# A change to a kernel

A Trainium2 kernel in raw Bass. Each change is traced through the code before it is run; then its result is given, and at the end why.

## The inputs

From the reference program:

~~~python
kernel_name = 'mk_perceiver_d4_seqx_r4_c803b6'
~~~

The reference program's inputs, by name, type and shape:

~~~text
x: float32 [2, 256, 256]
ctx_1024: float32 [2, 4096, 256]
L0_xattn_Wk: float32 [256, 256]
L0_xattn_Wv: float32 [256, 256]
L0_xattn_bv: float32 [256]
L0_xattn_Wq: float32 [256, 256]
L0_xattn_bq: float32 [256]
L0_xattn_Wo: float32 [256, 256]
L0_xattn_bo: float32 [256]
L0_attn_Wq: float32 [256, 256]
L0_attn_bq: float32 [256]
L0_attn_Wk: float32 [256, 256]
L0_attn_bk: float32 [256]
L0_attn_Wv: float32 [256, 256]
L0_attn_bv: float32 [256]
L0_attn_dist_emb: float32 [1023, 16]
L0_ffn_w_router: float32 [256, 8]
L0_ffn_w_up: float32 [7, 256, 1024]
L0_ffn_w_gate: float32 [7, 256, 1024]
L0_ffn_w_down: float32 [7, 1024, 256]
L0_ffn_ws_up: float32 [256, 1024]
L0_ffn_ws_gate: float32 [256, 1024]
L0_ffn_ws_down: float32 [1024, 256]
L1_xattn_ln_m_g: float32 [256]
L1_xattn_ln_m_b: float32 [256]
L1_xattn_ln_l_g: float32 [256]
L1_xattn_ln_l_b: float32 [256]
L1_xattn_Wq: float32 [256, 1024]
L1_xattn_Wkv: float32 [256, 2048]
L1_xattn_Wout: float32 [1024, 256]
L1_attn_Wq: float32 [256, 256]
L1_attn_Wk: float32 [256, 256]
L1_attn_Wv: float32 [256, 256]
L1_attn_Wo: float32 [256, 256]
L1_attn_Wbet: float32 [256, 16]
L1_attn_Wf: float32 [256, 16]
L1_attn_norm_w: float32 [256]
L1_ffn_Wg: float32 [256, 8]
L1_ffn_bg: float32 [8]
L1_ffn_W1: float32 [8, 256, 1024]
L1_ffn_b1: float32 [8, 1024]
L1_ffn_W2: float32 [8, 1024, 256]
L1_ffn_b2: float32 [8, 256]
L2_xattn_Wq: float32 [256, 256]
L2_xattn_bq: float32 [256]
L2_xattn_Wk: float32 [256, 256]
L2_xattn_bk: float32 [256]
L2_xattn_Wv: float32 [256, 256]
L2_xattn_bv: float32 [256]
L2_xattn_Wo: float32 [256, 256]
L2_xattn_bo: float32 [256]
L2_attn_ln1_g: float32 [256]
L2_attn_ln1_b: float32 [256]
L2_attn_Wqkv: float32 [256, 768]
L2_attn_bqkv: float32 [768]
L2_attn_Wo: float32 [256, 256]
L2_attn_bo: float32 [256]
L2_attn_ln2_g: float32 [256]
L2_attn_ln2_b: float32 [256]
L2_attn_W1: float32 [256, 1024]
L2_attn_b1: float32 [1024]
L2_attn_W2: float32 [1024, 256]
L2_attn_b2: float32 [256]
L2_ffn_expert_embeddings: float32 [8, 256]
L2_ffn_first_linear: float32 [8, 512, 256]
L2_ffn_second_linear: float32 [8, 256, 512]
L3_xattn_Wq: float32 [256, 256]
L3_xattn_bq: float32 [256]
L3_xattn_Wk: float32 [256, 256]
L3_xattn_bk: float32 [256]
L3_xattn_Wv: float32 [256, 256]
L3_xattn_bv: float32 [256]
L3_xattn_Wo: float32 [256, 256]
L3_xattn_bo: float32 [256]
L3_attn_W_in: float32 [1024, 256]
L3_attn_conv_w: float32 [512, 4]
L3_attn_conv_b: float32 [512]
L3_attn_W_x: float32 [96, 512]
L3_attn_W_dt: float32 [512, 64]
L3_attn_b_dt: float32 [512]
L3_attn_A_log: float32 [512, 16]
L3_attn_D_param: float32 [512]
L3_attn_W_out: float32 [256, 512]
L3_ffn_gate_w: float32 [16, 256]
L3_ffn_ws_in: float32 [256, 256]
L3_ffn_vs_in: float32 [256, 256]
L3_ffn_ws_out: float32 [256, 256]
L3_ffn_e_win: float32 [16, 256, 128]
L3_ffn_e_vin: float32 [16, 256, 128]
L3_ffn_e_wout: float32 [16, 128, 256]
~~~

## The kernel

This version passes the check below. Parts that the changes do not touch are left out, as marked.

~~~python
import itertools
from contextlib import ExitStack, contextmanager
import numpy as np
import concourse.bass as bass
from concourse import mybir
ALU = mybir.AluOpType
ACT = mybir.ActivationFunctionType
F32 = mybir.dt.float32
BF16 = mybir.dt.bfloat16
U32 = mybir.dt.uint32
AX = mybir.AxisListType.X
P = 128
B = 2
S = 256
D = 256
KC = D // P
T = B * S
TT = T // P
# ... lines 19 to 25 stand in the diff
        self.all = sorted(nc.free_semaphores)
        assert self.all == list(range(self.all[0], self.all[0] + len(self.all)))
        self.rows = self.all[0:ROOM], self.all[ROOM:2 * ROOM]
        self.lasting = iter(self.all[2 * ROOM:])
        self.stages = 0
@contextmanager
def stage(nc, *names, repeated=False):
    numbers = NUMBERS["now"]
    row = numbers.rows[numbers.stages % 2]
    numbers.stages += 1
    with ExitStack() as held:
        sems = [held.enter_context(nc.semaphore(n, num=row[i])) for i, n in enumerate(names)]
        with nc.Block(no_gpsimd_drain=True) as block:
            yield (block, *sems)
# ... lines 40 to 50 left out
class Tensors:
# ... lines 52 to 57 left out
    def sb(self, name, shape, dt=F32):
        return self.held.enter_context(self.nc.sbuf_tensor(name, shape, dt))
    def sem(self, name):
        return self.held.enter_context(self.nc.semaphore(name, num=next(NUMBERS["now"].lasting)))
    def ps(self, name, shape, dt=F32):
        return self.held.enter_context(self.nc.psum_tensor(name, shape, dt))
# ... lines 64 to 66 left out
def layer_norm(nc, k, src, dst, name, dstT=None, gain=None, shift=None, eps=1e-5, fetch=None, idle=11):
    with Tensors(nc) as t, stage(nc, name + "_load", name + "_stats", name + "_var", name + "_std", name + "_rstd", name + "_normed",
# ... lines 69 to 75 left out
        if dstT is not None:
            flip = t.ps(name + "_flip", [P, 2, KC, 512])
        if gain is not None:
            gb = t.sb(name + "_gb", [P, 2, KC])
            @block.sync
            def _(sp):
                sp.dma_start(gb[:, 0, :], gain).then_inc(load, 16)
                sp.dma_start(gb[:, 1, :], shift).then_inc(load, 16)
                if fetch is not None:
                    fetch(sp)
        elif fetch is not None:
# ... lines 87 to 105 left out
        def _(pe):
            keep_busy(nc, k, spare[:, :], idle)
            if dstT is not None:
# ... lines 109 to 115 left out
        def _(act):
            act.wait_ge(var_done, TT + 1)
            nc.scalar.activation(std[:, :], std[:, :], ACT.Sqrt).then_inc(std_done, 1)
            if gain is not None:
                act.wait_ge(load, 32)
            if dstT is not None:
                for half in range(2):
                    act.wait_ge(turned, HT * (half + 1))
                    for c in range(KC):
                        o, i = dstT[:, c, half * HT * P:(half + 1) * HT * P], flip[:, half, c, 0:HT * P]
                        if gain is not None:
                            nc.scalar.activation(o, i, ACT.Identity, bias=gb[:, 1, c:c + 1], scale=gb[:, 0, c:c + 1])
                        else:
                            nc.scalar.copy(o, i)
def projection_ahead(t, name, d, w, chunks=KC, bias=None):
    held = Ahead(t, name, 1 + (bias is not None))
    held.w = t.sb(name + "_w", [P, chunks, D])
    held.b = t.sb(name + "_b", [P, D]) if bias is not None else None
    def issue(sp):
        sp.dma_start(held.w[:, :, :], d[w]).then_inc(held.here, 16)
        if bias is not None:
# ... lines 137 to 157 left out
def copy_chunks(nc, act, flip, dst, chunks, turned, copied):
    for c in range(chunks):
        act.wait_ge(turned, c + 1)
        nc.scalar.copy(dst[:, c, :], flip[:, c % 2, :]).then_inc(copied, 1)
# ... lines 162 to 202 left out
def project_residual(nc, k, srcT, w, name, chunks=KC, bias=None, held=None):
    with Tensors(nc) as t, stage(nc, name + "_load", name + "_mm", name + "_sum") as (block, load, mm, summed):
# ... lines 205 to 223 left out
        def _(dve):
            if bias is not None:
                dve.wait_ge(here, loads)
                for i in range(TT):
                    last = nc.vector.tensor_tensor(k.X[:, i, :], k.X[:, i, :], br[:, :], ALU.add)
                last.then_inc(summed, 1)
# ... lines 230 to 233 left out
def context_attention_one_head(nc, k, d):
    KT = CTX // P
    STEPS = KT // 2
    NB = CTX // 512
    NP = QT * NB
# ... lines 239 to 241 left out
    with Tensors(nc) as t:
# ... lines 243 to 251 left out
        cT = t.sb("l0_cT", [P, B, KC, CTX])
# ... lines 253 to 256 left out
        with Tensors(nc) as u:
# ... lines 258 to 266 left out
            def fetch(sp):
# ... lines 268 to 270 left out
                sp.dma_start(cT[:, 0, :, span[0]], d["ctxT"][0][:, :, span[0]]).then_inc(loads[0], 16)
            def fetch_more(sp):
                for x in range(1, 4):
                    sp.dma_start(cT[:, 0, :, span[x]], d["ctxT"][0][:, :, span[x]]).then_inc(loads[x], 16)
# ... lines 275 to 281 left out
            with Tensors(nc) as v, stage(nc, "l0q_mm", "l0q_ev", "l0q_spread", "l0q_vo_mm") as (block, mm, ev, spread, vo_mm):
# ... lines 283 to 312 left out
                def _(act):
# ... lines 314 to 317 left out
                    for m in range(KC):
                        act.wait_ge(mm, KC + m + 1)
                        nc.scalar.copy(QK[:, m, :], ps[:, KC + m, :]).then_inc(ev, 1)
# ... lines 321 to 336 left out
        with Tensors(nc) as u, stage(nc, *["l0_" + n for n in names]) as (block, *sems):
            (casts, peaks, peak_read, diag, scored, exps, averaged, divided, normed, stat, var, root, rooted, norm, turned, copied,
             stored0, stored1) = sems
            stored = (stored0, stored1)
            pk = u.sb("l0_pk", [P, B, QT, NB])
            mx = u.sb("l0_mx", [P, B, QT])
# ... lines 343 to 350 left out
            psm = u.ps("l0_psm", [P, 2, 512])
# ... lines 352 to 355 left out
            def _(sp):
# ... lines 357 to 362 left out
                for x in range(4):
                    sp.wait_ge(loads[x], 16)
                    sp.dma_start(cT[:, 1, :, span[x]], d["ctxT"][1][:, :, span[x]]).then_inc(loads[x], 16)
                for x in range(4):
# ... lines 367 to 369 left out
                    sp.wait_ge(averaged, STEPS // 4 * (x + 1))
# ... lines 371 to 378 left out
            def _(pool):
                pool.wait_ge(peaks, NP)
# ... lines 381 to 384 left out
            def _(pe):
                def peak(b, n):
# ... lines 387 to 391 left out
                    if NP * b + n >= 2:
                        pe.wait_ge(peak_read, NP * b + n - 1)
# ... lines 394 to 397 left out
                def scores(b, s):
# ... lines 399 to 403 left out
                    if a >= 2:
                        pe.wait_ge(exps, a - 1)
# ... lines 406 to 413 left out
                    m.then_inc(scored, 1)
                def average(a):
                    b, s = divmod(a, STEPS)
                    pe.wait_ge(exps, a + 1)
# ... lines 418 to 426 left out
                    m.then_inc(averaged, 1)
                def turn(b, q):
# ... lines 429 to 450 left out
            def _(dve):
                def read(b, n):
                    dve.wait_ge(peaks, NP * b + n + 1)
                    nc.vector.reduce_max(pk[:, b, n % QT, n // QT:n // QT + 1], psm[:, n % 2, :], AX).then_inc(peak_read, 1)
                def diagonal(b):
                    dve.wait_ge(peak_read, NP * (b + 1))
                    nc.vector.reduce_max(mx[:, b, :], pk[:, b, :, :], AX).then_inc(normed, 1)
# ... lines 458 to 483 left out
                def divide(b):
                    dve.wait_ge(averaged, STEPS * (b + 1))
# ... lines 486 to 507 left out
            def _(act):
# ... lines 509 to 516 left out
                for a in range(B * STEPS):
                    b, s = divmod(a, STEPS)
                    act.wait_ge(scored, a + 1)
                    if a >= 2:
                        act.wait_ge(averaged, a - 1)
                    nc.scalar.activation(pr[:, a % 2, :, :], pss[:, a % 2, :, :], ACT.Exp, scale=SCALE).then_inc(exps, 1)
# ... lines 523 to 527 left out
        with Tensors(nc) as u, stage(nc, "l0_o_turned", "l0_o_copied", "l0_o_mm", "l0_o_sum") as (block, turned, copied, mm, summed):
# ... lines 529 to 543 left out
            def _(act):
                for c in range(KC):
                    act.wait_ge(turned, c + 1)
                    nc.scalar.copy(OT[:, c, :], flip[:, c, :]).then_inc(copied, 1)
# ... lines 548 to 554 left out
def linear_T(nc, k, srcT, dstT, w, name, bias=None, out_chunks=KC, in_chunks=KC):
    with Tensors(nc) as t, stage(nc, name + "_load", name + "_mm", name + "_ev") as (block, load, mm, ev):
# ... lines 557 to 576 left out
        def _(act):
            act.wait_ge(load, loads)
            for m in range(out_chunks):
# ... lines 580 to 582 left out
                else:
                    nc.scalar.copy(dstT[:, m, :], ps[:, m % 2, :]).then_inc(ev, 1)
# ... lines 585 to 592 left out
class NarrowContext:
    LAYERS = ("L2x", "L3x")
    CHUNK, CRING, SRING = 512, 4, 3
# ... lines 596 to 608 left out
        self.cT = t.sb("n_cT", [P, self.CRING, KC, self.CHUNK])
# ... lines 610 to 617 left out
def context_share(nc, k, d, cx, first, last, sems):
    (c_here0, c_here1, c_here2, c_here3, mm, read1, read2, read3, v_mm, v_ev, part1, part2, out0, out1, out2, v_out0, v_out1, v_out2) = sems
    c_here, outs, v_outs = (c_here0, c_here1, c_here2, c_here3), (out0, out1, out2), (v_out0, v_out1, v_out2)
    CRING, SRING, CHUNK, PER = cx.CRING, cx.SRING, cx.CHUNK, cx.PER
    mine = cx.PIECES[first:last]
    N = len(mine)
    TILES = KC * N
    def with_values(q):
        return sum(b for b, _, _ in mine[:q])
    class Share:
        turns = TILES + 2
        @staticmethod
        def load(sp, q):
            b, l, j = mine[q]
            if q >= CRING:
                sp.wait_ge(mm, KC * (q - CRING + 1))
                if with_values(q - CRING + 1):
                    sp.wait_ge(v_mm, PER // 2 * with_values(q - CRING + 1))
            sp.dma_start(cx.cT[:, q % CRING, :, :], d["ctxT"][b][:, :, j * CHUNK:(j + 1) * CHUNK]).then_inc(c_here[q % CRING], 16)
# ... lines 637 to 641 left out
        def transfers(sp):
            for q in range(N):
# ... lines 644 to 648 left out
                if b == 1:
                    y = with_values(q)
                    sp.wait_ge(v_ev, PER // 2 * (y + 1))
# ... lines 652 to 663 left out
        def products(pe, weights=()):
            def keys(n):
# ... lines 666 to 673 left out
                for c in range(KC):
                    i = nc.tensor.matmul(cx.psk[:, n % 4, :], cx.w[:, l, 0, c, m * P:(m + 1) * P], cx.cT[:, q % CRING, c, :],
                                         start=(c == 0), stop=(c == KC - 1), skip_group_check=True)
                i.then_inc(mm, 1)
            def values(n):
# ... lines 679 to 681 left out
                if y >= 2:
                    pe.wait_ge(v_ev, y - 1)
                for h in range(2):
                    kt = 2 * r + h
                    for c in range(KC):
                        i = nc.tensor.matmul(cx.psv[:, y % 2, h * D:(h + 1) * D], cx.cT[:, q % CRING, c, kt * P:(kt + 1) * P], cx.w[:, l, 1, c, :],
                                             start=(c == 0), stop=(c == KC - 1))
                i.then_inc(v_mm, 1)
# ... lines 690 to 704 left out
        def reads(act, n):
# ... lines 706 to 710 left out
            if n < TILES:
# ... lines 712 to 715 left out
                if mine[q][0] == 1:
                    y = with_values(q)
                    act.wait_ge(v_mm, PER // 2 * y + r + 1)
                    if r == 0 and y >= SRING:
                        act.wait_ge(v_outs[y % SRING], 16 * (y // SRING))
                    nc.scalar.copy(cx.vst[:, y % SRING, 2 * r:2 * r + 2, :, 0:HD16],
                                   cx.psv[:, (PER // 2 * y + r) % 2, :].rearrange("p (t h e) -> p t h e", t=2, h=NH)).then_inc(v_ev, 1)
# ... lines 723 to 725 left out
                read(n - 2, 2)
    return Share
def narrow_attention(nc, k, d, pre, KPd, Vd, OT):
    hd, UH, NU, VW, RING = HD16, 4, 4, HD16 + 1, 4
    STEPS = CTX // P
    SCALE = float(hd) ** -0.5
    UNITS = B * NU
    NJ = CTX // 512
    NP = UH * QT * NJ
    SLOTS, AHEAD, LATE = 32, 12, 4
    ROW_SLOT = 28
    CHUNK, CRING, SRING = 512, 4, 3
    NCH, PER = CTX // CHUNK, CHUNK // P
    NV = STEPS // 2
# ... lines 740 to 750 stand in the diff
        bias = u.sb(pre + "_b", [P, KC])
        wv = u.sb(pre + "_wv", [P, KC, D])
        cT = u.sb(pre + "_vcT", [P, CRING, KC, CHUNK])
        vst = u.sb(pre + "_vvst", [P, SRING, PER, NH, VW])
        pick_in = u.sb(pre + "_pick_in", [P, 4, P])
        pick = u.sb(pre + "_pick", [P, 4, P], BF16)
        bv = u.sb(pre + "_bv", [P, NU])
        sel = u.sb(pre + "_sel", [P, P])
        qp = u.sb(pre + "_qp", [P, 3, KC, T], BF16)
        QM = u.sb(pre + "_QM", [P, NU, 2, T], BF16)
        QS = u.sb(pre + "_QS", [P, NH, T], BF16)
        KH = u.sb(pre + "_KH", [P, 2, CTX], BF16)
        KS = u.sb(pre + "_KS", [P, 2, UH, CTX], BF16)
        V = u.sb(pre + "_V", [P, 2, STEPS, UH * VW])
# ... lines 765 to 770 stand in the diff
        pso = u.ps(pre + "_pso", [P, 512])
        def where(n):
            return n // NU, n % NU // 2, n % 2
        def peak_of(i):
            return i // (2 * 2 * QT), i // 4 % QT, i // 2 % 2 + 2 * (i % 2)
        def of_slot(n, x):
# ... lines 777 to 782 stand in the diff
                b, c, half = where(n)
                of_half = KPd[b, c][:, 64 * half:64 * half + 64, :].rearrange("x (r h) n -> r x (h n)", h=UH)
                into = KS[:, n % 2, :, :].rearrange("p h n -> p (h n)")
                for x in which:
                    parts = (of_half[:, 0:2], of_half[:, 0:2], of_half[:, 0:3:2])[x]
                    sp.dma_start(into[2 * hd * x:2 * hd * (x + 1)], parts).then_inc(ks_in[n % 2], 16)
            def values(n):
                b, x = divmod(n, NU)
                sp.dma_start(V[:, n % 2, :, :], Vd[b][:, :, x * UH * VW:(x + 1) * UH * VW]).then_inc(v_in[n % 2], 16)
            def leading(n):
                b, c, half = where(n)
                for x in range(2):
                    sp.dma_start(KH[64 * x:64 * x + 64, n % 2, :], KPd[b, c][0][64 * half:64 * half + 64]).then_inc(kh_in[n % 2], 16)
            def context(j):
                if j >= CRING:
                    sp.wait_ge(v_mm, PER // 2 * (j - CRING + 1))
                sp.dma_start(cT[:, j % CRING, :, :], d["ctxT"][0][:, :, j * CHUNK:(j + 1) * CHUNK]).then_inc(c_here[j % CRING], 16)
# ... lines 800 to 808 left out
            for c in range(KC):
                sp.dma_start(qscratch[:, c].rearrange("x p s -> p x s"), qp[:, :, c, :]).then_inc(scratch_out, 16)
            sp.dma_start(bv[:, :], d[pre + "_bvT"]).then_inc(wv_here, 16)
            sp.dma_start(sel[:, :], d["sum_rows"]).then_inc(wv_here, 16)
            sp.wait_ge(scratch_out, 16 * KC)
            for s, part in enumerate(QPART):
                sp.dma_start(QS[s // 2 * 2 * hd + s % 2:(s // 2 + 1) * 2 * hd:2, :, :].rearrange("p (x h) s -> p x h s", h=UH), qscratch[part].rearrange("c (x r h) s -> r (c x) h s", r=hd, h=UH)).then_inc(qs_in, 16)
            for j in range(NCH):
                if j + CRING < NCH:
                    context(j + CRING)
                sp.wait_ge(v_ev, PER // 2 * (j + 1))
# ... lines 820 to 826 left out
            stack(1)
            values(1)
            for n in range(UNITS - 2):
                sp.wait_ge(peak, n + 1)
                leading(n + 2)
                sp.wait_ge(scored, STEPS * (n + 1))
                stack(n + 2)
                sp.wait_ge(averaged, STEPS * (n + 1))
                values(n + 2)
        @block.gpsimd
        def _(pool):
            nc.gpsimd.memset(vst[:, :, :, :, hd:VW], 1.0).then_inc(ones_in, 1)
            pool.wait_ge(ones_in, 1)
            pool.wait_ge(sel_in, 1)
# ... lines 841 to 855 stand in the diff
                if first == 0 and last:
                    pe.wait_ge(kh_in[n % 2], 32 * (n // 2 + 1))
                    if n == 0:
                        pe.wait_ge(masked, 2)
                    elif n < NU:
                        pe.wait_ge(masked, n + 2)
# ... lines 862 to 868 stand in the diff
                y, h = divmod(i, 2)
                if i >= 4 and i % 2:
                    pe.wait_ge(masked_more, (i - 3) // 2)
                elif i >= 4:
                    pe.wait_ge(masked, i // 2 + 1)
                elif i >= 2:
                    pe.wait_ge(masked, i - 1)
                nc.tensor.matmul(pss[:, 2 + i % 2, :], pick[:, 2 * (y % 2) + h, :], qp[:, 0, y // 2, :], start=True, stop=True).then_inc(sel_mm, 1)
            def rows(n):
                pe.wait_ge(peak, n + 1)
                for e in range(2):
                    x = claim()
                    for h in range(2):
                        for qt in range(QT):
                            hq = (2 * e + h) * QT + qt
# ... lines 884 to 890 stand in the diff
                pe.wait_ge(o_copied, n + 1)
                nc.tensor.matmul(psm[:, x % 3, 0:S], sel[:, :], OT[:, y, b * S:(b + 1) * S], start=True, stop=True).then_inc(turn, 1)
            def scores(n, s):
                b = n // NU
                a = n * STEPS + s
                if s == 0:
                    pe.wait_ge(turn_read, rows_out[n])
                    pe.wait_ge(ks_in[n % 2], 16 * 3 * (n // 2 + 1))
                    if n < 2:
                        pe.wait_ge(ones_rows, n + 1)
                if a >= 2:
                    pe.wait_ge(exps, a - 1)
                for h in range(UH):
                    i = nc.tensor.matmul(pss[:, 2 * (a % 2) + h // 2, h % 2 * S:(h % 2 + 1) * S], KS[0:ONE + 1, n % 2, h, s * P:(s + 1) * P],
                                         QS[0:ONE + 1, n % NU * UH + h, b * S:(b + 1) * S], start=True, stop=True)
                i.then_inc(scored, 1)
            def average(n, s):
                a = n * STEPS + s
                pe.wait_ge(exps, a + 1)
                if s == 0:
                    pe.wait_ge(v_in[n % 2], 16 * (n // 2 + 1))
                    if n >= 1:
                        pe.wait_ge(o_copied, n)
                for h in range(UH):
                    i = nc.tensor.matmul(pso[32 * h:32 * h + VW, 0:S], V[:, n % 2, s, h * VW:(h + 1) * VW], pr[:, a % RING, h, :],
                                         start=(s == 0), stop=(s == STEPS - 1), skip_group_check=True)
                i.then_inc(averaged, 1)
            def first_values(n, h):
                j, r = divmod(n, PER // 2)
                if h == 0:
                    if r == 0:
                        pe.wait_ge(c_here[j % CRING], 16 * (j // CRING + 1))
                    if n >= 2:
                        pe.wait_ge(v_ev, n - 1)
                for c in range(KC):
                    kt = 2 * r + h
                    i = nc.tensor.matmul(pss[:, 2 + n % 2, h * D:(h + 1) * D], cT[:, j % CRING, c, kt * P:(kt + 1) * P], wv[:, c, :],
                                         start=(c == 0), stop=(c == KC - 1))
                if h == 1:
                    i.then_inc(v_mm, 1)
            keep_busy(nc, k, psm[:, 2, 0:P], 14)
# ... lines 932 to 937 left out
            for part in range(2):
                for m in range(KC):
                    pe.wait_ge(q_act, KC * part + m + 1)
                    nc.tensor.matmul(pss[:, m, :], k.less[:, :], qp[:, part, m, :], start=False, stop=True,
# ... lines 942 to 945 left out
            for n in range(NV):
                products(0, n * NP // NV, (2 * n + 1) * NP // NV // 2)
                if n == 0:
                    for i in range(2, 2 * NU):
                        picked(i)
                    pe.wait_ge(masked, NU + 1)
                    pe.wait_ge(masked_more, NU - 1)
                    pe.wait_ge(wv_here, 48)
                first_values(n, 0)
                products(0, (2 * n + 1) * NP // NV // 2, (n + 1) * NP // NV)
# ... lines 956 to 958 left out
            products(1, LATE, AHEAD)
            pe.wait_ge(cleared, 1)
            pe.wait_ge(qs_in, 16 * len(QPART))
            pe.wait_ge(v_ev, NV)
            for n in range(UNITS):
                for x in range(SLOTS):
# ... lines 965 to 967 left out
                    if n == UNITS - 1 and x % 4 == 2 and x // 4 < UNITS - 1:
                        denominators(x // 4)
                    if x == ROW_SLOT and n + 1 < UNITS:
                        rows(n + 1)
                    products(*of_slot(n, x))
# ... lines 973 to 975 left out
                    elif x == 0 and n >= 1:
                        average(n - 1, STEPS - 2)
                        average(n - 1, STEPS - 1)
            average(UNITS - 1, STEPS - 2)
            average(UNITS - 1, STEPS - 1)
            denominators(UNITS - 1)
            keep_busy(nc, k, pss[:, 0, 0:P], 10)
        @block.scalar
        def _(act):
            act.wait_ge(w_here, 48)
            for part in range(3):
                for m in range(KC):
                    act.wait_ge((q_mm, part1, part2)[part], m + 1)
                    nc.scalar.activation(qp[:, part, m, :], pss[:, m, :], ACT.Identity, bias=bias[:, m:m + 1]).then_inc(q_act, 1)
            for i in range(3, 2 * NU, 2):
                act.wait_ge(sel_mm, i + 1)
                nc.scalar.copy(QM[:, i // 2, 1, :], pss[:, 3, :]).then_inc(masked_more, 1)
            act.wait_ge(ones_in, 1)
            for n in range(NV):
                j, r = divmod(n, PER // 2)
                act.wait_ge(v_mm, n + 1)
                if r == 0 and j >= SRING:
# ... lines 998 to 1012 stand in the diff
                dve.wait_ge(chain, links[0])
            def written():
                x = taken[0]
                taken[0] += 1
                dve.wait_ge(turn, x + 1)
                return x
            def read_peaks(n, first, last):
# ... lines 1020 to 1033 stand in the diff
                                          psm[ONE:ONE + 1, x % 3, :].rearrange("p (h q) -> p h q", h=2)).then_inc(turn_read, 1)
            def copy_out(n):
                b, y = divmod(n, NU)
                dve.wait_ge(averaged, STEPS * (n + 1))
                nc.vector.tensor_copy(OT[:, y, b * S:(b + 1) * S], pso[:, 0:S]).then_inc(o_copied, 1)
            def normalize(n):
# ... lines 1040 to 1047 stand in the diff
            dve.wait_ge(w_here, 48)
            nc.vector.tensor_copy(pick[:, :, :], pick_in[:, :, :]).then_inc(sel_in, 1)
            for x in range(2):
                dve.wait_ge(sel_mm, x + 1)
                nc.vector.tensor_copy(QM[:, 0, x, :], pss[:, 2 + x, :]).then_inc(masked, 1)
            for i in range(2, 2 * NU, 2):
                dve.wait_ge(sel_mm, i + 1)
                nc.vector.tensor_copy(QM[:, i // 2, 0, :], pss[:, 2, :]).then_inc(masked, 1)
            read_peaks(0, 0, NP)
            read_peaks(1, 0, LATE)
            take_rows(0)
            read_peaks(1, LATE, AHEAD)
            for n in range(UNITS):
                for x in range(SLOTS):
                    if x == 1 and n >= 1:
                        copy_out(n - 1)
                    if n == UNITS - 1 and x % 4 == 2 and x // 4 < UNITS - 1:
                        normalize(x // 4)
                    if x == ROW_SLOT and n + 1 < UNITS:
                        take_rows(n + 1)
                    read_peaks(*of_slot(n, x))
            copy_out(UNITS - 1)
            normalize(UNITS - 1)
# ... lines 1071 to 1097 left out
def latent_attention(nc, k, d, pre, OT):
# ... lines 1099 to 1104 left out
    TILES = NK + NV
    STEPS = KT // 2
# ... lines 1107 to 1109 left out
    names = ("c_load0 c_load1 c_load2 c_load3 latents nt_here wq_load wk_load wv_load q_mm q_ev tile_mm tile_ev k_cast peaks peak_read peak rows row_in "
             "scored exps averaged sum_dve sum_pool den o_done chain").split()
    with Tensors(nc) as t:
        cT = t.sb(pre + "_cT", [P, KC, KEYS])
# ... lines 1114 to 1122 left out
        with nc.Fori(0, B) as b:
            with Tensors(nc) as u, stage(nc, *[pre + "_" + n for n in names], repeated=True) as (block, *sems):
                (c_load0, c_load1, c_load2, c_load3, latents, nt_here, wq_load, wk_load, wv_load, q_mm, q_ev, tile_mm, tile_ev, k_cast, peaks, peak_read, peak, rows, row_in,
                 scored, exps, averaged, sum_dve, sum_pool, den, o_done, chain) = sems
# ... lines 1127 to 1131 left out
                pk = u.sb(pre + "_pk", [P, KC, QT, 2, NB])
                mx = u.sb(pre + "_mx", [P, KC, 4])
# ... lines 1134 to 1137 left out
                psm = u.ps(pre + "_psm", [P, 2, 512])
                pso = u.ps(pre + "_pso", [P, 512])
                pst = u.ps(pre + "_pst", [P, 512])
                def averages_of(n):
                    return pso[:, 0:S] if n == 0 else psm[:, 1, 0:S]
# ... lines 1143 to 1146 left out
                def peak_banks(qt):
                    return psm[:, :, :] if qt == 0 else pss[:, 2:4, :]
                @block.sync
                def _(sp):
                    for g in range(GROUPS):
# ... lines 1152 to 1157 left out
                        if g == 0:
                            for x in range(4):
                                sp.dma_start(cT[:, :, x * CL:(x + 1) * CL], k.normedT[b][:, :, x * CL:(x + 1) * CL]).then_inc(c_loads[x], 16)
# ... lines 1161 to 1164 left out
                def _(pool):
                    nc.gpsimd.tensor_copy(nt[:, :, :], k.NT[:, :, bass.ds(b * S, S)]).then_inc(nt_here, 1)
                    nc.gpsimd.tensor_copy(cT[:, :, CTX:KEYS], k.NT[:, :, bass.ds(b * S, S)]).then_inc(latents, 1)
                    for g in range(GROUPS):
# ... lines 1169 to 1173 left out
                        for a in range(ALL):
                            n, s = divmod(a, STEPS)
                            A, U = ALL * g + a, KC * g + n
                            pool.wait_ge(exps, A + 1)
# ... lines 1178 to 1186 left out
                def _(pe):
# ... lines 1188 to 1198 left out
                    def peak_products(g, first, last):
                        for i in range(first, last):
                            m, j = divmod(i, NB)
                            o, w_ = NQ[j]
                            if i == 0:
                                pe.wait_ge(q_ev, QEV * (g + 1))
                                if g >= 1:
                                    pe.wait_ge(o_done, KC * g)
                                    pe.wait_ge(exps, ALL * g)
# ... lines 1208 to 1216 left out
                    def tile(g, n):
# ... lines 1218 to 1221 left out
                        elif g >= 1:
                            pe.wait_ge(exps, ALL * g - 1)
# ... lines 1224 to 1243 left out
                    def peak_rows(g, m):
                        U = KC * g + m
                        pe.wait_ge(peak, U + 1)
# ... lines 1247 to 1253 left out
                    def scores(g, a):
# ... lines 1255 to 1261 left out
                        if a >= 2:
                            pe.wait_ge(exps, ALL * g + a - 1)
# ... lines 1264 to 1274 left out
                        i.then_inc(scored, 1)
                    def average(g, a):
                        n, s = divmod(a, STEPS)
                        A, U = ALL * g + a, KC * g + n
                        pe.wait_ge(exps, A + 1)
# ... lines 1280 to 1290 left out
                        i.then_inc(averaged, 1)
# ... lines 1292 to 1335 left out
                def _(act):
# ... lines 1337 to 1346 left out
                    for g in range(GROUPS):
                        for n in range(TILES):
                            evict(g, n)
                        for a in range(ALL):
                            A = ALL * g + a
                            act.wait_ge(scored, A + 1)
                            if A >= RING:
                                act.wait_ge(averaged, A - RING + 1)
# ... lines 1355 to 1357 left out
                            nc.scalar.activation(pr[:, A % RING, :, :, :].rearrange("p h e q -> p (h e q)"),
                                                 pss[:, x:x + 2, :].rearrange("p h n -> p (h n)"), ACT.Exp, scale=SCALE).then_inc(exps, 1)
                @block.vector
                def _(dve):
                    links = [0]
                    def link(i):
                        links[0] += 1
                        i.then_inc(chain, 1)
                        dve.wait_ge(chain, links[0])
                    def take_queries(g):
                        dve.wait_ge(q_mm, g + 1)
                        for m in range(KC):
                            nc.vector.tensor_copy(Q[:, g % 2, m, :], psm[:, 0, m * S:(m + 1) * S]).then_inc(q_ev, 1)
                            nc.vector.tensor_copy(Qb[:, g % 2, m, :], psm[:, 0, m * S:(m + 1) * S]).then_inc(q_ev, 1)
                    def read_peaks(g, first, last):
                        for i in range(first, last):
                            m, j = divmod(i, NB)
                            for qt in range(QT):
                                n = QT * (PEAKS * g + i) + qt + 1
                                dve.wait_ge(peaks, n)
                                nc.vector.reduce_max(pk[:, m, qt, :, j], peak_banks(qt)[:, :, 0:NQ[j][1]], AX).then_inc(peak_read, 1)
                            if j == NB - 1:
                                dve.wait_ge(peak_read, n)
                                link(nc.vector.reduce_max(mx[:, m, :], pk[:, m, :, :, :].rearrange("p t h j -> p (t h) j"), AX))
                                nc.vector.tensor_scalar(mx[:, m, :], mx[:, m, :], -1.0, None, ALU.mult).then_inc(peak, 1)
# ... lines 1383 to 1387 left out
                    def sum_step(g, a):
                        n, s = divmod(a, STEPS)
                        A, U = ALL * g + a, KC * g + n
                        dve.wait_ge(exps, A + 1)
# ... lines 1392 to 1442 left out
    STEPS = body * chunks
# ... lines 1444 to 1541 left out
def route(nc, k, d, name, E, kind, W, capacity=0, pos=None, loaded=None, held=None):
    K2 = kind in ("capacity_slots", "capacity_tokens")
    with Tensors(nc) as t, stage(nc, name + "_load", name + "_mm", name + "_chain", name + "_act", name + "_shifted", name + "_choices") as (
# ... lines 1545 to 1591 left out
        def _(dve):
            links = [0]
            def link(i):
                links[0] += 1
                i.then_inc(chain, 1)
                dve.wait_ge(chain, links[0])
# ... lines 1598 to 1669 left out
def layer0_ff(nc, k, d):
    E, CH, MT, RING = 8, 8, 10, 3
    PER = CH // 2
    PW = 2 * (2 * KC * P + D)
    SLOTS = MT * P
# ... lines 1675 to 1677 left out
    with Tensors(nc) as t:
# ... lines 1679 to 1705 left out
        with stage(nc, *[name + "_" + n for n in names]) as (block, *sems):
# ... lines 1707 to 1729 left out
            first = t.sb(name + "_first", [P, E])
# ... lines 1731 to 1733 left out
            of_slot = t.sb(name + "_of_slot", [P, TT], U32)
# ... lines 1735 to 1777 left out
            def _(pe):
# ... lines 1779 to 1795 left out
                def turn(j):
# ... lines 1797 to 1876 left out
            def _(dve):
                links = [0]
                def link(i):
                    links[0] += 1
                    i.then_inc(chain, 1)
                    dve.wait_ge(chain, links[0])
# ... lines 1883 to 1958 left out
def layer1_ff(nc, k, d):
    E, CH, CAP = 8, 8, -(-12 * T * 2 // 80)
    CW, TAIL = 160, 32
    RING, PER = 6, CH // 2
# ... lines 1963 to 1966 left out
    with Tensors(nc) as t:
# ... lines 1968 to 1989 left out
        with stage(nc, *[name + "_" + n for n in names]) as (block, *sems):
# ... lines 1991 to 2024 left out
            def _(pe):
# ... lines 2026 to 2053 left out
                def turn(kt):
# ... lines 2055 to 2167 left out
def layer2_ff(nc, k, d):
# ... lines 2169 to 2171 left out
    with Tensors(nc) as t:
# ... lines 2173 to 2191 left out
        with stage(nc, *[name + "_" + n for n in names]) as (block, *sems):
# ... lines 2193 to 2212 left out
            def _(pe):
# ... lines 2214 to 2234 left out
                def turn(kt):
# ... lines 2236 to 2399 left out
def self_attention(nc, k, d, pre, held, qT, kT, V, O, relative):
    hd, HPC, RW = HD16, P // HD16, 3 * P
    N = B * NH
# ... lines 2403 to 2411 left out
    with Tensors(nc) as u:
        names = "masked scaled_keys rel_dve rel_act rel out0 out1 out2 out3 add0 add1 add2 add3 add4 add5 add6 add7 scored summed peak expd turned pT_done av evicted flipped chain scaled added".split()
        with stage(nc, *[pre + "_" + n for n in names]) as (block, *sems):
# ... lines 2415 to 2422 left out
            mx = u.sb(pre + "_mx", [P, N, QT])
# ... lines 2424 to 2481 left out
            def _(pe):
                def turn(n):
# ... lines 2484 to 2510 left out
                def products(p, x):
                    side, i = divmod(x, 2)
# ... lines 2513 to 2575 left out
            def _(dve):
                links = [0]
                def link(i):
                    links[0] += 1
                    i.then_inc(chain, 1)
                    dve.wait_ge(chain, links[0])
# ... lines 2582 to 2597 left out
                def normalize(f):
                    b, _, c, _ = where(4 * f)
                    first = 4 * f % HPC // 2
# ... lines 2601 to 2720 left out
def layer2_self(nc, k, d):
    with Tensors(nc) as t:
# ... lines 2723 to 2730 left out
        with Tensors(nc) as u:
            weights = latent_weights(u, d, "s2")
            tables = attention_tables(u, d, "s2", False)
            turns = rotation_ahead(u, d, "s2r")
# ... lines 2735 to 2801 left out
ROW = 3 * HD16 + C8
def delta_blocks(nc, k, d, heads, gates, packed, own, cx, last):
    NB = GROUP // C8
    NG = S // GROUP
    with Tensors(nc) as t, stage(nc, "b_load", "b_zero", "b_chain", "b_prod", "b_used", "b_done", "b_out", *["bn_" + n for n in cx.SEMS]) as (
# ... lines 2807 to 2814 left out
        X = t.sb("b_X", [P, NB, C8, 2 * HD16])
        kp = t.sb("b_kp", [P, NB, C8, HD16])
        qp = t.sb("b_qp", [P, C8, NB, C8, HD16])
        tmp = t.sb("b_tmp", [P, NB, C8, 2 * HD16])
        pk = t.sb("b_packed", [P, NB, C8 + 1, ROW])
# ... lines 2820 to 2861 left out
        def _(dve):
            links = [0]
            def link(i):
                links[0] += 1
                i.then_inc(chain, 1)
                dve.wait_ge(chain, links[0])
# ... lines 2868 to 3009 left out
def layer1_self(nc, k, d):
    heads = nc.dram_tensor("delta_heads", (3, B, NH, S, HD16), F32, kind="Internal").ap()
    gates = nc.dram_tensor("delta_gates", (2, B, NH, S), F32, kind="Internal").ap()
    with Tensors(nc) as t:
# ... lines 3014 to 3108 left out
        with Tensors(nc) as u, stage(nc, "g_turned", "g_copied", "g_chain", "g_root") as (block, turned, copied, chain, root):
# ... lines 3110 to 3121 left out
            def _(dve):
                links = [0]
                def link(i):
                    links[0] += 1
                    i.then_inc(chain, 1)
                    dve.wait_ge(chain, links[0])
# ... lines 3128 to 3149 left out
def layer3_self(nc, k, d):
    DI, NS, R, KW = 512, 16, 64, 4
# ... lines 3152 to 3154 left out
    with Tensors(nc) as t:
# ... lines 3156 to 3223 left out
        with Tensors(nc) as u, stage(nc, "n_mm", "n_ev", "n_dmm", "n_pre", "n_exp", "n_chain", "n_turned", "n_row", "n_crow") as (
# ... lines 3225 to 3271 left out
            def _(dve):
                links = [0]
                def link(i):
                    links[0] += 1
                    i.then_inc(chain, 1)
                    dve.wait_ge(chain, links[0])
# ... lines 3278 to 3295 left out
        with Tensors(nc) as u, stage(nc, "o_zero", "o_dx", "o_turned", "o_copied_dve", "o_copied_act", "o_diag", "o_abar", "o_bu", "o_scan", "o_prod",
                                     "o_last", "o_sum", "o_skip", "o_chain") as (
                block, zero, dx_done, turned, copied_dve, copied_act, diag, abar, bu_done, scan, prod, last, summed, skip, chain):
            UNITS = 2 * NS
# ... lines 3300 to 3490 left out
~~~

## The check

Each version is built for the chip and then run in the instruction-level simulator with its race detector on. The run must end, and the outputs must be finite and agree with the reference within bounds. A version can fail by a data race, a semaphore race, a deadlock, NaN or inf, wrong values, a read of memory that it has not written, or a refusal by the build. The simulator fills memory that was never written with NaN and refuses most reads of bytes that still belong to an earlier tile. The race detector takes semaphore waits and drains, with what follows from them, as order. Queue order serves between TensorE's matmuls and transposes, except in the row-tile case below; on another engine it does not order a compute instruction's write after an earlier compute instruction's read, whatever the distance. It also counts as data races, when nothing orders them, two engines on one PSUM bank and 32-partition quadrant, reads included; two matmuls from different row tiles of one tiling mode into one bank and quadrant; and two Pool instructions in which different Q7 cores both read or both write the same 16 partitions, the cores being counted from each operand's start partition. A wait on an engine's compute instruction covers its earlier compute instructions. Most reads of SBUF or PSUM bytes last written under another tensor's name are refused, padding included.

## Change 1, to the kernel above

~~~diff
--- before.py
+++ after.py
@@ -19,7 +19,7 @@
 QT = S // P
 CTX = 4096
 NH = 16
-ROOM = 40
+ROOM = 44
 NUMBERS = {}
 class Numbers:
     def __init__(self, nc):
@@ -740,11 +740,12 @@
     KPART = (0, 1, 0, 1, 0, 2)
     QPART = (0, 0, 1, 1, 2, 0)
     ONE = len(KPART) * hd
+    ASIDE, FOLDS = NJ - 1, 3
     names = ("w_here wv_here q_mm q_act part1 part2 sel_mm sel_in masked masked_more scratch_out qs_in kh_in0 kh_in1 ks_in0 ks_in1 v_in0 v_in1 cleared ones_rows ones_in "
-             "c_here0 c_here1 c_here2 c_here3 v_mm v_ev v_out0 v_out1 v_out2 turn turn_read peak scored exps averaged o_copied chain").split()
+             "c_here0 c_here1 c_here2 c_here3 v_mm v_ev v_out0 v_out1 v_out2 turn turn_read aside aside_read folded peak scored exps averaged o_copied chain").split()
     with Tensors(nc) as u, stage(nc, *[pre + "_" + n for n in names]) as (block, *sems):
         (w_here, wv_here, q_mm, q_act, part1, part2, sel_mm, sel_in, masked, masked_more, scratch_out, qs_in, kh_in0, kh_in1, ks_in0, ks_in1, v_in0, v_in1, cleared,
-         ones_rows, ones_in, c_here0, c_here1, c_here2, c_here3, v_mm, v_ev, v_out0, v_out1, v_out2, turn, turn_read, peak, scored, exps, averaged, o_copied, chain) = sems
+         ones_rows, ones_in, c_here0, c_here1, c_here2, c_here3, v_mm, v_ev, v_out0, v_out1, v_out2, turn, turn_read, aside, aside_read, folded, peak, scored, exps, averaged, o_copied, chain) = sems
         kh_in, ks_in, v_in, c_here, v_outs = (kh_in0, kh_in1), (ks_in0, ks_in1), (v_in0, v_in1), (c_here0, c_here1, c_here2, c_here3), (v_out0, v_out1, v_out2)
         qscratch = nc.dram_tensor(pre + "_query_parts", (3, KC, P, T), BF16, kind="Internal").ap()
         w = u.sb(pre + "_w", [P, KC, D])
@@ -765,6 +766,7 @@
         pk = u.sb(pre + "_pk", [P, 2, UH * QT, NJ])
         mx = u.sb(pre + "_mx", [P, 2, UH * QT], BF16)
         pr = u.sb(pre + "_pr", [P, RING, UH, S])
+        side, most = cT[:, 0, :, :], cT[:, 1, :, :]
         rec = pick_in[:, :, :].rearrange("p (n x) q -> p n (x q)", n=2)
         pss = u.ps(pre + "_pss", [P, 4, 512])
         psm = u.ps(pre + "_psm", [P, 3, 512])
@@ -777,6 +779,11 @@
             i = AHEAD + x * NP // SLOTS
             m, i = (n + 1, i) if i < NP else (n + 2, i - NP)
             return (m, i, i + NP // SLOTS) if m < UNITS else (m, 0, 0)
+        def beside(n, i):
+            return n >= 1 and i % 8 == 7 and i // 8 < ASIDE
+        turns = {}
+        def beside_before(n, i):
+            return ASIDE * (n - 1) + i // 8
         @block.sync
         def _(sp):
             def stack(n, which=range(3)):
@@ -841,15 +848,37 @@
             nc.gpsimd.memset(KS[ONE:ONE + 1, 0, :, :], 1.0).then_inc(ones_rows, 1)
             pool.wait_ge(ones_rows, 1)
             nc.gpsimd.memset(KS[ONE:ONE + 1, 1, :, :], 1.0).then_inc(ones_rows, 1)
+            for n in range(1, UNITS):
+                for y in range(ASIDE):
+                    c = ASIDE * (n - 1) + y
+                    pool.wait_ge(aside, c + 1)
+                    if y == 0:
+                        if n >= 3:
+                            pool.wait_ge(peak, n - 1)
+                        i = nc.gpsimd.tensor_copy(most[:, n % 2, :], side[:, c % 2, :])
+                    else:
+                        pool.wait_ge(aside_read, c)
+                        i = nc.gpsimd.tensor_tensor(most[:, n % 2, :], most[:, n % 2, :], side[:, c % 2, :], ALU.max)
+                    i.then_inc(aside_read, 1)
+                pool.wait_ge(aside_read, ASIDE * n)
+                for y in range(FOLDS):
+                    e = 512 >> y + 1
+                    if y:
+                        pool.wait_ge(folded, FOLDS * (n - 1) + y)
+                    nc.gpsimd.tensor_tensor(most[:, n % 2, 0:e], most[:, n % 2, 0:e], most[:, n % 2, e:2 * e], ALU.max).then_inc(folded, 1)
         @block.tensor
         def _(pe):
             taken = [0]
+            by_dve, readers = [0], []
             rows_out = {}
-            def claim():
+            def claim(side_copy=None):
                 x = taken[0]
                 taken[0] += 1
                 if x >= 3:
-                    pe.wait_ge(turn_read, x - 2)
+                    pe.wait_ge(*readers[x - 3])
+                if side_copy is None:
+                    by_dve[0] += 1
+                readers.append((turn_read, by_dve[0]) if side_copy is None else (aside, side_copy + 1))
                 return x
             def products(n, first, last):
                 b, y = divmod(n, NU)
@@ -862,7 +891,8 @@
                         pe.wait_ge(masked_more, n)
                 for i in range(first, last, 2):
                     j, qt, h = peak_of(i)
-                    for r, x in enumerate((claim(), claim())):
+                    for r, x in enumerate((claim(), claim(beside_before(n, i + 1) if beside(n, i + 1) else None))):
+                        turns[n, i + r] = x
                         nc.tensor.matmul(psm[:, x % 3, :], QM[64 * r:64 * r + 64, y, h, b * S + qt * P:b * S + (qt + 1) * P],
                                          KH[64 * r:64 * r + 64, n % 2, j * 512:(j + 1) * 512], start=True, stop=True).then_inc(turn, 1)
             def picked(i):
@@ -884,7 +914,7 @@
                             i = nc.tensor.matmul(psm[ONE:ONE + 1, x % 3, h * S + qt * P:h * S + (qt + 1) * P], mx[:, n % 2, hq:hq + 1],
                                                  k.less[:, :], start=True, stop=True)
                     i.then_inc(turn, 1)
-                rows_out[n] = taken[0]
+                rows_out[n] = by_dve[0]
             def denominators(n):
                 x = claim()
                 b, y = divmod(n, NU)
@@ -998,15 +1028,27 @@
                     act.wait_ge(v_outs[j % SRING], 16 * (j // SRING))
                 nc.scalar.copy(vst[:, j % SRING, 2 * r:2 * r + 2, :, 0:hd],
                                pss[:, 2 + n % 2, :].rearrange("p (t h e) -> p t h e", t=2, h=NH)).then_inc(v_ev, 1)
+            def copy_beside(n, first, last):
+                for i in range(first, last):
+                    if beside(n, i):
+                        c = beside_before(n, i)
+                        act.wait_ge(turn, turns[n, i] + 1)
+                        if c >= 2:
+                            act.wait_ge(aside_read, c - 1)
+                        nc.scalar.copy(side[:, c % 2, :], psm[:, turns[n, i] % 3, :]).then_inc(aside, 1)
+            copy_beside(1, 0, AHEAD)
             for a in range(UNITS * STEPS):
                 act.wait_ge(scored, a + 1)
                 if a >= RING:
                     act.wait_ge(averaged, a - RING + 1)
                 nc.scalar.activation(pr[:, a % RING, :, :].rearrange("p h q -> p (h q)"),
                                      pss[:, 2 * (a % 2):2 * (a % 2) + 2, :].rearrange("p x q -> p (x q)"), ACT.Exp, scale=SCALE).then_inc(exps, 1)
+                if a % 2:
+                    for x in (a % STEPS - 1, a % STEPS):
+                        copy_beside(*of_slot(a // STEPS, x))
         @block.vector
         def _(dve):
-            links, taken = [0], [0]
+            links, taken, reads = [0], [0], [0]
             def link(i):
                 links[0] += 1
                 i.then_inc(chain, 1)
@@ -1020,14 +1062,24 @@
                 for i in range(first, last):
                     j, qt, h = peak_of(i)
                     x = written()
+                    if beside(n, i):
+                        continue
+                    reads[0] += 1
                     nc.vector.reduce_max(pk[:, n % 2, h * QT + qt, j:j + 1], psm[:, x % 3, :], AX).then_inc(turn_read, 1)
-                    if i == NP - 1:
-                        dve.wait_ge(turn_read, x + 1)
+                    if i == NP - 1 and n == 0:
+                        dve.wait_ge(turn_read, reads[0])
                         nc.vector.reduce_max(mx[:, n % 2, :], pk[:, n % 2, :, :], AX).then_inc(peak, 1)
+                    elif i == NP - 1:
+                        dve.wait_ge(turn_read, reads[0])
+                        nc.vector.reduce_max(mx[:, n % 2, 0:UH * QT - 1], pk[:, n % 2, 0:UH * QT - 1, :], AX)
+                        dve.wait_ge(folded, FOLDS * n)
+                        link(nc.vector.reduce_max(pk[:, n % 2, UH * QT - 1, 0:1], most[:, n % 2, 0:64], AX))
+                        nc.vector.reduce_max(mx[:, n % 2, UH * QT - 1:UH * QT], pk[:, n % 2, UH * QT - 1:UH * QT, 0::NJ - 1], AX).then_inc(peak, 1)
             def take_rows(n):
                 b, h0 = n // NU, n % NU * UH
                 for e in range(2):
                     x = written()
+                    reads[0] += 1
                     if n == 0:
                         dve.wait_ge(qs_in, 16 * len(QPART))
                     nc.vector.tensor_copy(QS[ONE:ONE + 1, h0 + 2 * e:h0 + 2 * e + 2, b * S:(b + 1) * S],
@@ -1040,8 +1092,9 @@
                 b, y = divmod(n, NU)
                 part = OT[:, y, b * S:(b + 1) * S]
                 x = written()
+                reads[0] += 1
                 nc.vector.reciprocal(rec[:, n % 2, :], psm[:, x % 3, 0:S]).then_inc(turn_read, 1)
-                dve.wait_ge(turn_read, x + 1)
+                dve.wait_ge(turn_read, reads[0])
                 link(nc.vector.tensor_tensor(rec[:, n % 2, :], part, rec[:, n % 2, :], ALU.mult))
                 nc.vector.tensor_scalar(part, rec[:, n % 2, :], bv[:, y:y + 1], None, ALU.add)
             nc.vector.memset(pso[:, :], 0.0).then_inc(cleared, 1)
~~~

### Trace

1. The diff, in order.
- `ROOM` goes 40 → 44 (semaphore numbers per row).
- Constants `ASIDE = 7` and `FOLDS = 3`; semaphores `aside`, `aside_read`, `folded`.
- `side = cT[:, 0]` and `most = cT[:, 1]`, each [128, 2, 512] F32.
- Helpers `beside`, `turns`, `beside_before`.
- Pool: a running max into `most`, then three folds.
- PE: `claim` waits on the actual reader of the psm bank; `turns` is recorded; `rows_out` counts DVE reads only.
- ACT: `copy_beside` moves psm banks to `side`.
- DVE: skips the `beside` tiles, counts `reads`, and splits the final reduce.

2. Semaphore numbers. The names count 21 in the first string line. The second has 4 c_here, v_mm, v_ev, 3 v_out, turn, turn_read, 3 new, peak, scored, exps, averaged, o_copied, chain, which is 20. Total 41, against 38 before. 41 fits in 44. `lasting` starts 8 numbers later; how many lasting numbers are drawn stands in left-out lines. The unpacking tuple has the same names in the same order.

3. Which tiles are diverted? `peak_of(i)` with i%8 == 7 gives qt = 1, h = 1 + 2 = 3, so row h*QT+qt = 7. `i // 8 < 7` takes j = 0..6; i = 63 (j = 7) stays on DVE and writes pk[7, 7]. `0::NJ - 1` on 8 columns picks 0 and 7: the folded max and the j = 7 max. Columns 1..6 of row 7 are skipped by the stride, and the other reduce reads rows 0:7 only. All eight chunks are covered and no unwritten byte is read.

4. Order of copies. `copy_beside(1, 0, 12)` finds i = 7, c = 0. In the loop, slot x covers i = 12+2x and 13+2x, so i%8 == 7 falls at x = 1, 5, 9, 13, 17, 21 for unit n+1 (c = 1..6 for unit 1). x = 25 holds i = 63, not diverted. x = 29 holds (n+2, 7), c = 7 for unit 2. For n = 6, x = 21 gives c = 48; from x = 26 the range is empty, and n = 7 is empty. Hence c runs 0..48 in order, 49 = 7*7, as Pool's loops expect. All these slots are odd, so ACT visits each after exp a = x.

5. Does PE reuse a psm bank too early? Claim x waits `readers[x - 3]`, the last user of bank x%3. For a DVE tile this is (turn_read, number of DVE claims through it); DVE raises turn_read once per non-diverted peak, row tile or denominator, in claim order. For a diverted tile it is (aside, c+1), and ACT raises aside after reading that very bank. ACT's copy waits `turn, turns[n, i] + 1`. Writes from row tiles 0 and 64 into one bank are thus separated by a completed read. ACT and DVE never share a psm bank, since the handover goes through PE. `turns` is filled in the tensor block, which stands before the scalar block.

6. Can the new DVE wait counts be wrong? At i = 63 `reads[0]` has just been raised for that tile, so the wait covers every pk write, including pk[7, 7]. Row tiles and `normalize` raise it as well. `rows_out[n] = by_dve[0]` counts through the second row tile, matching take_rows. Each wait equals the increments issued so far.

7. Is cT free? ACT reaches its first copy only after `v_mm >= 16`, the last value matmul, and PE had waited on c_here for chunks 4 and 5, the last DMA users of slots 0 and 1. Pool first writes `most` after aside >= 1, which follows from that. Same tensor name and F32 throughout, so neither overlap nor a naming refusal arises.

8. Side ring. ACT writes c from 2 on after `aside_read >= c - 1`, meaning Pool operation c-2 finished; for c = 7 this is operation 5, the last reader of side[1]. Pool reads c after aside >= c+1. Both directions are closed.

9. Pool chain. The y ≥ 1 max waits `aside_read >= c`, the previous Pool operation. The first fold waits 7n; later folds wait 3(n-1)+y. Widths are 256, 128, 64, leaving the max in 0:64. In-place output equals in0 exactly, and in1 is disjoint. For n = 3, most[1] is overwritten after peak >= 2, raised after unit 1's final reduce; DVE had waited folded >= 3, so unit 1's folds are ordered too. n = 7 waits 6, unit 5's peak. All operands start at partition 0, so every core keeps its 16 partitions. They are in SBUF; the Trainium skill's GPSIMD reference forbids only PSUM, which the ACT copy avoids.

10. DVE's split reduce. The folded value is written into pk[7, 0] and `link` waits for it before the last reduce. The first reduce has no increment, but peak on the later DVE instruction covers it. Could mx be rewritten under PE's rows(n-2)? take_rows(n-2) already waited on the turn raised by those matmuls. pk[7, 0] is protected from its older read because rows(n-2) waited peak >= n-1 before that turn. SP's KH refill waits peak; DVE still calls `written()` for diverted tiles before `continue`, so every product is finished.

11. Deadlock at the start? PE issues (1,7), and (1,10) waits aside >= 1. ACT has finished its value copies, whose matmuls PE has issued, and its copy waits only turn. In the loop, slot 1's diverted tile is needed by slot 3's second claim. ACT copies it after exp(1), whose scores are issued by PE no later than the slot pacing requires; the exact score lines 965-967 are left out, but `scores(a)` waits exps a-1 for a >= 2 and, at s == 0, also `turn_read`, `ks_in` and, for n < 2, `ones_rows`.

12. Slot 28: rows(n+1) waits peak. DVE needs folded, hence c of slot 21, copied after exp(21). Pool depends on nothing later; for n ≥ 3 its peak wait names a unit two back. PE's claims in slots 26 and 27 wait on DVE reads that follow only this peak. No cycle appears.

13. Shapes: reduce outputs are [128,7] from [128,7,8], [128,1] from [128,64], and [128,1] from [128,1,2]. ACT's copy is [128,512] PSUM to SBUF in F32. `chain` gains one increment per unit, counted by `links`.

14. Forecast: nothing found breaks. The riskiest access is ACT's read of a psm bank beside PE's reuse of it, closed by `pe.wait_ge(*readers[x - 3])` with (aside, c+1). The residual risks are left-out score placement and the lasting semaphore supply.

Verdict before the run: it passes the check (chance of passing: 88 in 100).

### Result

The version was refused by the build.

~~~text
AssertionError: tensor_tensor on nc.gpsimd: max with in0 dt.float32, in1 dt.float32 and out dt.float32 has no Pool-engine datapath: with a floating-point out the Pool engine runs only pow, or add, subtract and mult on floating-point inputs (neuron-cc: NCC_IBIR766 "the Pool engine only supports pow/add/subtract/mult for float TensorTensor", or NCC_IXCG966 / NCC_IXCG083 when in0 is a 32- or 64-bit integer); use nc.vector.tensor_tensor
  line 590, in layer2_cross: cross16(nc, k, d, "L2x")
  line 1130, in cross16: narrow_attention(nc, k, d, pre, KPd, Vd, OT)
  line 843, in narrow_attention: @block.gpsimd
  line 861, in _: i = nc.gpsimd.tensor_tensor(most[:, n % 2, :], most[:, n % 2, :], side[:, c % 2, :], ALU.max)
~~~

## Trying a fix

The build refuses `ALU.max` in a Pool `tensor_tensor` whose two inputs and output are float32. The message names the running max `i = nc.gpsimd.tensor_tensor(most[:, n % 2, :], ..., ALU.max)` at its line 861; the change added it on F32 slices of `cT`. The three folds use the same operation and would be refused next. Step 9 checked order and partitions, not whether Pool has the operation. A repair that stays with Pool's `tensor_tensor` must supply the larger value from pow, add, subtract and mult. Moving the work to DVE would return the passes that the change took off it. The identity max(a, b) = 0.5 * (a + b + ((a - b) ** 2) ** 0.5) stays on Pool; `cT` slots 2 and 3 give its scratch and its constant. Each intermediate result needs a wait or an explicit drain before the step that reads it, since Pool queue order is not enough.

~~~diff
--- before.py
+++ after.py
@@ -743,8 +743,8 @@
     ASIDE, FOLDS = NJ - 1, 3
     names = ("w_here wv_here q_mm q_act part1 part2 sel_mm sel_in masked masked_more scratch_out qs_in kh_in0 kh_in1 ks_in0 ks_in1 v_in0 v_in1 cleared ones_rows ones_in "
-             "c_here0 c_here1 c_here2 c_here3 v_mm v_ev v_out0 v_out1 v_out2 turn turn_read aside aside_read folded peak scored exps averaged o_copied chain").split()
+             "c_here0 c_here1 c_here2 c_here3 v_mm v_ev v_out0 v_out1 v_out2 turn turn_read aside aside_read folded pool_step peak scored exps averaged o_copied chain").split()
     with Tensors(nc) as u, stage(nc, *[pre + "_" + n for n in names]) as (block, *sems):
         (w_here, wv_here, q_mm, q_act, part1, part2, sel_mm, sel_in, masked, masked_more, scratch_out, qs_in, kh_in0, kh_in1, ks_in0, ks_in1, v_in0, v_in1, cleared,
-         ones_rows, ones_in, c_here0, c_here1, c_here2, c_here3, v_mm, v_ev, v_out0, v_out1, v_out2, turn, turn_read, aside, aside_read, folded, peak, scored, exps, averaged, o_copied, chain) = sems
+         ones_rows, ones_in, c_here0, c_here1, c_here2, c_here3, v_mm, v_ev, v_out0, v_out1, v_out2, turn, turn_read, aside, aside_read, folded, pool_step, peak, scored, exps, averaged, o_copied, chain) = sems
         kh_in, ks_in, v_in, c_here, v_outs = (kh_in0, kh_in1), (ks_in0, ks_in1), (v_in0, v_in1), (c_here0, c_here1, c_here2, c_here3), (v_out0, v_out1, v_out2)
         qscratch = nc.dram_tensor(pre + "_query_parts", (3, KC, P, T), BF16, kind="Internal").ap()
@@ -768,4 +768,5 @@
         pr = u.sb(pre + "_pr", [P, RING, UH, S])
         side, most = cT[:, 0, :, :], cT[:, 1, :, :]
+        gap, halves = cT[:, 2, 0, :], cT[:, 3, 0, :]
         rec = pick_in[:, :, :].rearrange("p (n x) q -> p n (x q)", n=2)
         pss = u.ps(pre + "_pss", [P, 4, 512])
@@ -849,4 +850,19 @@
             pool.wait_ge(ones_rows, 1)
             nc.gpsimd.memset(KS[ONE:ONE + 1, 1, :, :], 1.0).then_inc(ones_rows, 1)
+            steps = [0]
+            def stepped(i):
+                steps[0] += 1
+                i.then_inc(pool_step, 1)
+                pool.wait_ge(pool_step, steps[0])
+            def larger(a, b, e):
+                g, half = gap[:, 0:e], halves[:, 0:e]
+                stepped(nc.gpsimd.tensor_tensor(g, a, b, ALU.subtract))
+                stepped(nc.gpsimd.tensor_tensor(g, g, g, ALU.mult))
+                stepped(nc.gpsimd.tensor_tensor(g, g, half, ALU.pow))
+                stepped(nc.gpsimd.tensor_tensor(a, a, b, ALU.add))
+                stepped(nc.gpsimd.tensor_tensor(a, a, g, ALU.add))
+                return nc.gpsimd.tensor_tensor(a, a, half, ALU.mult)
+            pool.wait_ge(aside, 1)
+            stepped(nc.gpsimd.memset(halves, 0.5))
             for n in range(1, UNITS):
                 for y in range(ASIDE):
@@ -859,5 +875,5 @@
                     else:
                         pool.wait_ge(aside_read, c)
-                        i = nc.gpsimd.tensor_tensor(most[:, n % 2, :], most[:, n % 2, :], side[:, c % 2, :], ALU.max)
+                        i = larger(most[:, n % 2, :], side[:, c % 2, :], 512)
                     i.then_inc(aside_read, 1)
                 pool.wait_ge(aside_read, ASIDE * n)
@@ -866,5 +882,5 @@
                     if y:
                         pool.wait_ge(folded, FOLDS * (n - 1) + y)
-                    nc.gpsimd.tensor_tensor(most[:, n % 2, 0:e], most[:, n % 2, 0:e], most[:, n % 2, e:2 * e], ALU.max).then_inc(folded, 1)
+                    larger(most[:, n % 2, 0:e], most[:, n % 2, e:2 * e], e).then_inc(folded, 1)
         @block.tensor
         def _(pe):
~~~

Every Pool `tensor_tensor` added now uses an operation that the message allows. Slots 2 and 3 are touched only after `aside` reaches 1, hence after the last value matmul. The stage has 42 names within 44. Rounding stays small beside the bfloat16 `mx`, and the peak is subtracted from numerator and denominator alike. What remains is whether pow accepts a tensor exponent, and whatever the refused build hid: score placement in left-out lines and the lasting semaphores. Chance of passing: 77 in 100.

The patched version failed with a data race.

~~~text
RaceCondition: Serialization hazard (Pool instruction with Q7 core 0 writing SBUF partitions 96-111 then Pool instruction with Q7 core 6 writing SBUF partitions 96-111): the earlier instruction is Pool instruction #597 and engine Pool is only synchronized with Pool instructions through #596 when the current instruction issues; two Q7 cores both reading, or both writing, the same 16 SBUF partitions at the same time can corrupt data and hang the Pool engine (seen on trn2 hardware). Make the Pool engine wait for the earlier instruction's completion before it issues the current one.
Earlier instruction:
I-14409 :  PL Memset wait:S[L2x_ones_rows]>=1 out=[dt.bfloat16@L2x_KS_set+3162112:[[32768, 1], [1, 16384]]] mode=Const constant=16256  update:S[L2x_ones_rows]++1
Current instruction:
[cut]
~~~

### A second try, on top of the first

The first fault is gone: the build accepted pow, and the run reached a Pool hazard that the refusal had hidden. The earlier instruction, Pool #597, is the memset of `KS[ONE:ONE + 1, 1, :, :]`: `ONE` is 6 * 16 = 96, so core 0, counted from the operand's start, writes partitions 96-111. The current instruction is cut, but its core 6 writes the same partitions, as a full-height operand from partition 0 does; it is very likely the memset of `halves`. Pool is known finished only through #596, since the second ones-row memset was the last Pool work before the change and nothing on Pool waited for it. Waiting for `aside` does not cover it. The change's own first `tensor_copy` into `most` would have met the same hazard. The repair is `pool.wait_ge(ones_rows, 2)` directly behind that memset, which covers all later Pool work.

~~~diff
--- before.py
+++ after.py
@@ -850,4 +850,5 @@
             pool.wait_ge(ones_rows, 1)
             nc.gpsimd.memset(KS[ONE:ONE + 1, 1, :, :], 1.0).then_inc(ones_rows, 1)
+            pool.wait_ge(ones_rows, 2)
             steps = [0]
             def stepped(i):
~~~

The two ones-row memsets raise `ones_rows` to exactly 2 and depend on nothing that follows, so the wait ends and orders #597 before every full-height Pool instruction. Later Pool operands all start at partition 0, and each intermediate step waits for the one before. No semaphore is added. The risk left is in the parts not yet run: the handover among ACT, Pool and DVE, the numerical result of pow, and score placement in left-out lines. Chance of passing: 80 in 100.

The patched version passed the check.

The run confirms that both faults are gone: Pool max is built from allowed operations, and `pool.wait_ge(ones_rows, 2)` orders the memset on partition 96 before later Pool work. The patch cures both for the check; the patched version was not run on a chip. It gives up the exact max for a rounded one, and uses six dependent Pool operations for each max. That the outputs agree holds for the drawn inputs.

## Why change 1 failed

The deciding rule comes from the build's message: an ALU operation that VectorE runs on float32 is not thereby available to Pool's `tensor_tensor`. Before the change, the printed Pool lines of this block were memsets, so the rule was never met.

The refusal hid a second fault. Pool counts its Q7 cores from the operand's start partition, so an operand starting at `ONE` and one starting at 0 give the same 16 partitions to different cores. Program order does not order those cores; a wait on the earlier instruction's completion does. Before the change, the `ones_rows` memset was the last Pool instruction printed in the block, and the waits between the earlier memsets protected the rest. The change put full-height Pool work straight behind it, and its wait for `aside` does not follow from that memset.

On a chip. The build refuses this version, so no program exists and nothing reaches a chip.

The trace in hindsight. Step 9 went wrong twice. It says "the Trainium skill's GPSIMD reference forbids only PSUM" and closes the Pool chain on memory, partitions and waits. The ALU operation was not checked against the engine: that the operands lie in SBUF does not show that Pool has the operation. The diff showed the engine and the operation, and `cT` takes the default dtype F32.

It also says "All operands start at partition 0, so every core keeps its 16 partitions". That is true of the new operands, but the Pool instruction just before them starts at partition 96. The comparison had to begin with that context line, which stands in the diff.

Step 14 named score placement and semaphore supply as the residual risks and left out both points. The counts recounted here hold: 41 names under `ROOM = 44`, seven diverted tiles per unit, copies 0 to 48, and the peak counts of step 9. The passing run of the patched version found no fault in the handover among PE, ACT, Pool and DVE, which steps 5 to 8 traced.

Three details of the trace are wrong without deciding the result. In step 11, the diverted tile of slot 1 is i = 15, and the claim three later is i = 18, the first claim of slot 3 and not the second. In step 12, the claims of slot 26 and the first of slot 27 wait on reads that come before the peak; only the second claim of slot 27 waits on one that follows it. In step 13, `chain` gains its increment only for units 1 to 7, since unit 0 takes the other branch.

To carry over. When a change moves elementwise work to Pool, first check the ALU operation and the output dtype of every new `nc.gpsimd.tensor_tensor`: by the build's message, a floating-point output allows only pow, or add, subtract and mult on floating-point inputs. Then compare the start partitions of each new Pool instruction's operands with those of the earlier Pool instructions that no wait orders before it. Wait for the earlier one's completion where different cores would both read or both write the same 16 partitions, or where the two instructions share bytes and either one writes them, on the same core too.
